# Routing work of the last sequence moved to earlier chunks, and a new pace for the closing row scatters

A Trainium2 kernel in raw Bass, reviewed for correctness before it was run.

## The reference

~~~python
import numpy as np
import jax
import jax.numpy as jnp
def _softmax(x, axis=-1):
    return jax.nn.softmax(x, axis=axis)
def _gelu(x):
    return jax.nn.gelu(x, approximate=True)
def _silu(x):
    return jax.nn.silu(x)
def _sigmoid(x):
    return jax.nn.sigmoid(x)
def _layernorm(x, axis=-1, eps=1e-05):
    m = jnp.mean(x, axis=axis, keepdims=True)
    v = jnp.var(x, axis=axis, keepdims=True)
    return (x - m) / jnp.sqrt(v + eps)
def _scatter_add(tgt, idx, src, axis=0):
    return tgt.at[idx].add(src)
def _segment_sum(src, seg, n):
    return jax.ops.segment_sum(src, seg, n)
kernel_name = 'mk_sandwich_d1_jaxref_r8_dd99a0'
def setup_inputs(seed: int=0):
    np.random.seed(seed)
    _w = jnp.asarray
    def _L0_attn_setup():
        import jax, jax.numpy as jnp
        import numpy as np
        B, T, HID = (2, 256, 128)
        H, HKV, D = (16, 4, 64)
        GLR = 16
        GATE_LOGIT_NORMALIZER = 16.0
        EPS = 1e-06
        def _gla(q, k, v, g):
            scale = q.shape[-1] ** (-0.5)
            qs = jnp.moveaxis(q * scale, 2, 0)
            ks_ = jnp.moveaxis(k, 2, 0)
            vs = jnp.moveaxis(v, 2, 0)
            gs = jnp.moveaxis(g, 2, 0)
            S0 = jnp.zeros(q.shape[:2] + (q.shape[-1], v.shape[-1]), q.dtype)
            def step(S, inp):
                qt, kt, vt, gt = inp
                S = jnp.exp(gt)[..., None] * S + kt[..., None] * vt[..., None, :]
                o = jnp.einsum('bhk,bhkv->bhv', qt, S)
                return (S, o)
            S, o = jax.lax.scan(step, S0, (qs, ks_, vs, gs))
            return (jnp.moveaxis(o, 0, 2), S)
        key = jax.random.key(seed)
        ks = jax.random.split(key, 8)
        w = lambda k, shape: jax.random.normal(k, shape, jnp.float32) * 0.02
        return dict(hidden_states=jax.random.normal(ks[0], (B, T, HID), jnp.float32), Wq=w(ks[1], (HID, H * D)), Wk=w(ks[2], (HID, HKV * D)), Wv=w(ks[3], (HID, HKV * D)), Wo=w(ks[4], (H * D, HID)), Wg1=w(ks[5], (HID, GLR)), Wg2=w(ks[6], (GLR, HKV * D)), bg2=jnp.zeros((HKV * D,), jnp.float32), g_norm_weight=jnp.ones((D,), jnp.float32))
    _L0_attn_in = _L0_attn_setup()
    def _L0_ffn_setup():
        import jax, jax.numpy as jnp
        import numpy as np
        TOP_K = 2
        NUM_EXPERTS = 8
        B, T, H, F = (4, 256, 128, 512)
        key = jax.random.key(seed)
        ks = jax.random.split(key, 6)
        s_in = 1.0 / np.sqrt(H)
        s_ff = 1.0 / np.sqrt(F)
        return {'x': jax.random.normal(ks[0], (B, T, H), dtype=jnp.float32), 'router_w': jax.random.normal(ks[1], (NUM_EXPERTS, H), dtype=jnp.float32) * s_in, 'router_b': jax.random.normal(ks[2], (NUM_EXPERTS,), dtype=jnp.float32) * 0.01, 'gate_w': jax.random.normal(ks[3], (NUM_EXPERTS, F, H), dtype=jnp.float32) * s_in, 'up_w': jax.random.normal(ks[4], (NUM_EXPERTS, F, H), dtype=jnp.float32) * s_in, 'down_w': jax.random.normal(ks[5], (NUM_EXPERTS, H, F), dtype=jnp.float32) * s_ff}
    _L0_ffn_in = _L0_ffn_setup()
    _d = {'L0_attn_hidden_states': _L0_attn_in['hidden_states'], 'L0_attn_Wq': _L0_attn_in['Wq'], 'L0_attn_Wk': _L0_attn_in['Wk'], 'L0_attn_Wv': _L0_attn_in['Wv'], 'L0_attn_Wo': _L0_attn_in['Wo'], 'L0_attn_Wg1': _L0_attn_in['Wg1'], 'L0_attn_Wg2': _L0_attn_in['Wg2'], 'L0_attn_bg2': _L0_attn_in['bg2'], 'L0_attn_g_norm_weight': _L0_attn_in['g_norm_weight'], 'L0_ffn_router_w': _L0_ffn_in['router_w'], 'L0_ffn_router_b': _L0_ffn_in['router_b'], 'L0_ffn_gate_w': _L0_ffn_in['gate_w'], 'L0_ffn_up_w': _L0_ffn_in['up_w'], 'L0_ffn_down_w': _L0_ffn_in['down_w']}
    _x0 = _d['L0_attn_hidden_states']
    _d['L0_attn_hidden_states'] = jax.random.normal(jax.random.fold_in(jax.random.key(seed), 1), (16, 512, 128), dtype=_x0.dtype)
    del _x0
    return _d
def reference(L0_attn_hidden_states, L0_attn_Wq, L0_attn_Wk, L0_attn_Wv, L0_attn_Wo, L0_attn_Wg1, L0_attn_Wg2, L0_attn_bg2, L0_attn_g_norm_weight, L0_ffn_router_w, L0_ffn_router_b, L0_ffn_gate_w, L0_ffn_up_w, L0_ffn_down_w):
    def _L0_attn_ref(hidden_states, Wq, Wk, Wv, Wo, Wg1, Wg2, bg2, g_norm_weight):
        import jax, jax.numpy as jnp
        import numpy as np
        B, T, HID = (2, 256, 128)
        H, HKV, D = (16, 4, 64)
        GLR = 16
        GATE_LOGIT_NORMALIZER = 16.0
        EPS = 1e-06
        def _gla(q, k, v, g):
            scale = q.shape[-1] ** (-0.5)
            qs = jnp.moveaxis(q * scale, 2, 0)
            ks_ = jnp.moveaxis(k, 2, 0)
            vs = jnp.moveaxis(v, 2, 0)
            gs = jnp.moveaxis(g, 2, 0)
            S0 = jnp.zeros(q.shape[:2] + (q.shape[-1], v.shape[-1]), q.dtype)
            def step(S, inp):
                qt, kt, vt, gt = inp
                S = jnp.exp(gt)[..., None] * S + kt[..., None] * vt[..., None, :]
                o = jnp.einsum('bhk,bhkv->bhv', qt, S)
                return (S, o)
            S, o = jax.lax.scan(step, S0, (qs, ks_, vs, gs))
            return (jnp.moveaxis(o, 0, 2), S)
        b, t, _ = hidden_states.shape
        split = lambda x, h: jnp.transpose(x.reshape(b, t, h, D), (0, 2, 1, 3))
        q = jax.nn.relu(split(hidden_states @ Wq, H))
        k = jax.nn.relu(split(hidden_states @ Wk, HKV))
        v = split(hidden_states @ Wv, HKV)
        gk = jax.nn.log_sigmoid(split(hidden_states @ Wg1 @ Wg2 + bg2, HKV)) / GATE_LOGIT_NORMALIZER
        rep = lambda x: jnp.repeat(x, H // HKV, axis=1)
        o, _ = _gla(q, rep(k), rep(v), rep(gk))
        o = jnp.transpose(o, (0, 2, 1, 3))
        var = jnp.mean(jnp.square(o), axis=-1, keepdims=True)
        o = g_norm_weight * (o * jax.lax.rsqrt(var + EPS))
        return o.reshape(b, t, H * D) @ Wo
    def _L0_ffn_ref(x, router_w, router_b, gate_w, up_w, down_w):
        import jax, jax.numpy as jnp
        import numpy as np
        TOP_K = 2
        NUM_EXPERTS = 8
        B, T, H, F = (4, 256, 128, 512)
        logits = jnp.einsum('bth,eh->bte', x, router_w) + router_b
        topv, topi = jax.lax.top_k(logits, TOP_K)
        gates = jax.nn.softmax(topv, axis=-1)
        def body(acc, inputs):
            e, gw, uw, dw = inputs
            w = jnp.sum(gates * (topi == e), axis=-1)
            h = jax.nn.silu(jnp.einsum('bth,fh->btf', x, gw)) * jnp.einsum('bth,fh->btf', x, uw)
            y = jnp.einsum('btf,hf->bth', h, dw)
            return (acc + y * w[..., None], None)
        init = jnp.zeros_like(x)
        xs = (jnp.arange(NUM_EXPERTS), gate_w, up_w, down_w)
        out, _ = jax.lax.scan(body, init, xs)
        return out
    x = L0_attn_hidden_states
    x = x + _layernorm(_L0_attn_ref(_layernorm(x, axis=-1), L0_attn_Wq, L0_attn_Wk, L0_attn_Wv, L0_attn_Wo, L0_attn_Wg1, L0_attn_Wg2, L0_attn_bg2, L0_attn_g_norm_weight), axis=-1)
    x = x + _layernorm(_L0_ffn_ref(_layernorm(x, axis=-1), L0_ffn_router_w, L0_ffn_router_b, L0_ffn_gate_w, L0_ffn_up_w, L0_ffn_down_w), axis=-1)
    return x
_drawn_inputs = setup_inputs
def setup_inputs(seed=0):
    import zlib
    import numpy as np
    out = dict(_drawn_inputs(seed))
    spreads = {'L0_attn_bg2': (0.0, 0.1), 'L0_attn_g_norm_weight': (1.0, 0.2)}
    factors = {'L0_attn_Wg1': 6.342, 'L0_attn_Wg2': 5.695}
    for name, (base, spread) in spreads.items():
        noise = np.random.default_rng([zlib.crc32(name.encode()), seed]).standard_normal(out[name].shape)
        drawn = base * np.exp(spread * noise) if base else spread * noise
        out[name] = jnp.asarray(drawn.astype(out[name].dtype))
    for name, factor in factors.items():
        out[name] = (out[name] * factor).astype(out[name].dtype)
    return out
~~~

## The kernel before

This version passed the check below.

Parts that the change does not touch are left out, as marked.

~~~python
from contextlib import ExitStack
import numpy as np
import concourse.bass as bass
from concourse import mybir
P = 128
F32 = mybir.dt.float32
U32 = mybir.dt.uint32
I32 = mybir.dt.int32
BF16 = mybir.dt.bfloat16
ALU = mybir.AluOpType
ACT = mybir.ActivationFunctionType
LOG_EXP = "natural_log_exp_and_others"
SILU = "silu_and_others"
AX = mybir.AxisListType.X
D = 64
C = 64
HID = 128
LOW = 16
PAIRS = 2
R = 4
E = 8
FF = 512
FB = FF // P
ROWS = 256
XW = HID + 2
NORM_EPS = 1e-6
LN_EPS = 1e-5
GATE_NORMALIZER = 16.0
C_IDENT, C_MASK, C_TRI, C_IOTA = 0, 128, 192, 320
C_EPS_HEAD, C_EPS_LN, C_BASE = 328, 329, 330
C_ONES = C_BASE + 8
C_GOAL = C_ONES + 8
C_PAD = C_GOAL + 8
PAD_ROWS = 6
TJ = 8
DEEP = 4
ACT_TILES = 6
LAST_LEAST = 3
C_BG = C_PAD + PAD_ROWS
C_GN = C_BG + PAIRS
C_RW = C_GN + 1
C_RB = C_RW + E
C_HALF = C_RB + E
C_LEAST = C_HALF + 2
C_END = C_LEAST + E
def build(nc, x, wq, wk, wv, wo, wg, wgate, wup, wdown, consts, out):
    S, L, _ = x.shape
    NC = L // C
    NT = L // P
    T = S * L
    CAP = T + ROWS
    TILES = 2 * T // ROWS + E - 1 + LAST_LEAST
    TC = T // P // TJ
    ctx = ExitStack()
    with ctx:
        def sb(name, shape, dt=F32):
            return ctx.enter_context(nc.sbuf_tensor(name, shape, dt))
        def ps(name, shape):
            return ctx.enter_context(nc.psum_tensor(name, shape, F32))
        def sem(name):
            return ctx.enter_context(nc.semaphore(name))
        xs_dram = nc.dram_tensor("expert_rows", (E * CAP + ROWS, XW), F32).ap()
        ys_dram = nc.dram_tensor("expert_out", (2 * T + ROWS, HID), F32).ap()
        x1_dram = nc.dram_tensor("after_attention", (T, HID), F32).ap()
# ... lines 65 to 120 left out
        x1 = sb("x1", [P, NT, HID])
        x1n = sb("x1n", [P, 2, NT, XW])
        x1nT = sb("x1nT", [P, NT, P])
        logit = sb("logit", [P, NT, E])
# ... lines 125 to 129 left out
        place = sb("place", [P, NT, E])
        base = sb("base", [P, E])
        placed = sb("placed", [P, 2, NT, E])
        rowf = sb("rowf", [P, 2, NT])
        rowi = sb("rowi", [P, 2, NT], U32)
        last_rowi = sb("last_rowi", [P, 2, NT], U32)
        diff = sb("diff", [P, NT])
# ... lines 137 to 146 left out
        cum_i = sb("cum_i", [P, E], U32)
        end_i = sb("end_i", [P, E], U32)
        xt = sb("xt", [P, 2, XW])
        tail_next = sb("tail_next", [P, 2, 2])
# ... lines 151 to 161 left out
        W = TJ * HID
# ... lines 163 to 180 left out
        UPTO = [4, NC - 1]
        merge_bank = [pW[:, 0:HID], pJ[0][:, 0:HID], pW[:, 0:HID], pW[:, 0:HID]]
        def gate_bank(j, p):
            return pO[p][:].rearrange("p k v -> p (k v)") if at_start(j) else pJ[0][:]
        def state_turn(n):
            c = n // 2 - 1 if n % 2 == 0 and n >= 2 else None
            return c
        block = ctx.enter_context(nc.Block())
# ... lines 189 to 279 left out
        place_ready = sem("place_ready")
        base_ready = sem("base_ready")
        placed_ready = sem("placed_ready")
        rowf_ready = sem("rowf_ready")
# ... lines 284 to 289 left out
        kept = sem("kept")
        scattered = sem("scattered")
        dve_step = sem("dve_step")
        counts_ready = sem("counts_ready")
        ends_ready = sem("ends_ready")
        tail_in = sem("tail_in")
        pad_out = sem("pad_out")
# ... lines 297 to 312 left out
        FIRST = 1
        WHOLE = range(NT)
        HALVES = [range(0, NT // 2), range(NT // 2, NT)]
# ... lines 316 to 325 left out
        FIRST_W = [(cst, consts), (wg_sb, wg)]
        KV_W = [(wk_sb, wk), (wv_sb, wv)]
        REST_W = [(wo_sb, wo)]
        BIG = [(wgate_sb, wgate), (wup_sb, wup), (wdown_sb, wdown)]
        ysum = ys_dram[0:2 * T].rearrange("(k p n m) h -> k n p (m h)", k=2, p=P, m=TJ)
        @block.sync
        def _(sp):
# ... lines 333 to 336 left out
            for dst, src in REST_W:
                sp.dma_start(dst[:], src).then_inc(rest_in, 16)
            for credited in (x1_ready, x1nT_ready, base_ready, x1_out, x1n_ready, h_ready,
                             y_ready, y_free, y_psum, xt_psum, tail_next_ready, tail_kept):
                sp.sem_inc(credited, FIRST)
            for dst, src in BIG:
                sp.dma_start(dst[:], src).then_inc(tail_in, 16)
            def sequence(i, ahead, last=False):
# ... lines 345 to 351 left out
                if last:
                    sp.dma_start(xs_dram[E * CAP:E * CAP + ROWS].rearrange("(p t) h -> p t h", p=P),
                                 zeros[:, 0:2, :]).then_inc(pad_out, 16)
                    sp.wait_ge(ends_ready, 1)
                    for e in range(E):
                        first = sp.value_load(end_i[0:1, e:e + 1], min_val=e * CAP, max_val=e * CAP + T - L)
                        sp.dma_start(xs_dram[bass.ds(first, PAD_ROWS * P)].rearrange("(p a) h -> p a h", p=P),
                                     zeros[:]).then_inc(pad_out, 16)
# ... lines 360 to 370 left out
            ends = [sp.value_load(cum_i[0:1, e:e + 1], min_val=e + 1, max_val=TILES) for e in range(E)]
            sp.wait_ge(scattered, 16 * 2 * NT * S)
            def load_rows(first):
                sp.dma_start(xt[:], xs_dram[bass.ds(first, ROWS)].rearrange("(t p) h -> p t h", p=P))\
                  .then_inc(xt_in, 16)
            def load_tile(e, t):
# ... lines 377 to 380 left out
                if e == 0:
                    load_rows(t * ROWS)
                else:
                    load_rows(nc.s_assert_within(
                        (t - ends[e - 1]) * ROWS + e * CAP, min_val=e * CAP, max_val=(e + 1) * CAP - ROWS,
                        skip_runtime_bounds_check_because="tile t of expert e lies in its own rows"))
            for e in range(E):
                with sp.Fori(0 if e == 0 else ends[e - 1], ends[e]) as t:
                    load_tile(e, t)
            total = ends[E - 1]
# ... lines 391 to 402 left out
            for n in range(TC):
                if n < TC - 1:
                    sp.wait_ge(c_res, 2 * n + 2)
                else:
                    sp.wait_ge(c_last, 2)
                sp.dma_start(ob[n], ya[n]).then_inc(c_out, 16)
            sp.wait_ge(c_out, TC * 16)
        @block.tensor
        def _(pe):
            mm, tr = nc.tensor.matmul, nc.tensor.transpose
            def norm_transposes(j, routed=False):
                pe.wait_ge(xn_ready, j * NT + NT)
                if routed:
                    pe.wait_ge(an_ready, (j - 1) * NT)
                for t in range(NT):
# ... lines 418 to 422 left out
            def gate_logits(j, p):
                if p == 0:
                    pe.wait_ge(xnT_ready, j + 1)
                elif not at_start(j):
                    pe.wait_ge(relz_ready, j * 2 + 1)
                mm(gate_bank(j, p), w12_sb[:, p, :], xnT[:], start=True, stop=True).then_inc(z_psum, 1)
            def project_keys(j, routed=False):
                if not at_start(j):
                    pe.wait_ge(relz_ready, j * 2 + 2)
                if not at_start(j):
                    pe.wait_ge(an_ready, j * NT - 2)
                for p in range(PAIRS):
                    if p == 1 and routed:
                        pe.wait_ge(base_ready, FIRST + j - 1)
                    mm(pJ[p][:], wk_sb[:, p, :], xnT[:], start=True, stop=True).then_inc(k_psum, 1)
            def project_values(j):
                if not at_start(j):
                    pe.wait_ge(a_ready, j * NC)
                for g in range(NT // 2):
# ... lines 442 to 452 left out
            def project_queries(j, turns=range(PAIRS * R)):
                for b in turns:
                    if b < 2:
                        pe.wait_ge(v_ready, j * 8 + 4 * b + 4)
                    elif b < 4:
                        pe.wait_ge(k_ready, j * 2 + b - 1)
                    else:
                        pe.wait_ge(q_ready, j * 8 + b - 3)
                    mm(four[b % 4][:], wq_sb[:, b // R, b % R, :], xnT[:],
# ... lines 462 to 473 left out
            def scores(i, c):
                if c >= 2:
                    pe.wait_ge(a_ready, i * NC + c)
                else:
                    pe.wait_ge(q_ready, i * 8 + 8)
                settle(pe)
# ... lines 480 to 486 left out
            def outputs(i, c):
                pe.wait_ge(a_ready, i * NC + c + 1)
                if c >= 2:
                    pe.wait_ge(on_ready, i * NC + c - 1)
                else:
                    pe.wait_ge(raw_ready, i * (NC - 1) + NC - 1)
                if c > 0:
# ... lines 494 to 513 left out
            def merge_heads(i, t, more):
                pe.wait_ge(ot_ready, i * NC + 2 * t + 2)
                if t == 1 and more:
                    pe.wait_ge(relz_ready, i * 2 + 4)
                elif t == 2:
                    pe.wait_ge(an_ready, i * NT + 1)
                elif t == 3:
                    pe.wait_ge(an_ready, i * NT + 3)
                elif t == 0 and more:
                    pe.wait_ge(xnT_ready, i + 2)
                elif t == 0:
                    pe.wait_ge(an_ready, i * NT)
                for b in range(PAIRS * R):
                    last = mm(merge_bank[t], oT[:, t % 2, b, :, :].rearrange("p a c -> p (a c)"), wo_sb[:, b, :],
                              start=(b == 0), stop=(b == PAIRS * R - 1))
                last.then_inc(w_psum, 1)
            def chunks(i, more, routed):
                scores(i, 0)
                for c in range(NC):
                    outputs(i, c)
                    if more and c == 2:
                        norm_transposes(i + 1, routed)
                    if c % 2 == 0 and c + 2 < NC:
                        scores(i, c + 2)
                    if c in (3, 5, 7):
                        merge_heads(i, (c - 3) // 2, more)
                    if c > 0:
                        out_transposes(i, c - 1)
                    if more and c in (2, 3):
                        gate_logits(i + 1, c - 2)
                    if routed and c == 2:
                        router_transposes(i - 1, i - 1, x1n)
                    if routed and c == 4:
                        logits(i - 1)
                    if routed and c == 5:
                        ranks(i - 1)
            def router_transposes(i, n, rows, tiles=WHOLE):
                pe.wait_ge(x1n_ready, FIRST + i * NT + tiles[-1] + 1)
                for t in tiles:
                    last = tr(pJ[1][:, t * P:(t + 1) * P], rows[:, 0, t, 0:HID], ident)
                last.then_inc(x1nT_psum, 1)
            def logits(n, tiles=WHOLE):
                pe.wait_ge(x1nT_ready, FIRST + n + 1)
                for t in tiles:
                    last = mm(pJ[1][:, t * E:(t + 1) * E], x1nT[:, t, :], rw_sb, start=True, stop=True)
                last.then_inc(logit_psum, 1)
            def ranks(n, tiles=WHOLE):
                pe.wait_ge(both_ready, n + 1)
                for t in tiles:
                    o = pJ[1][:, t * E:(t + 1) * E]
                    for u in range(tiles[0], t):
                        mm(o, ones[:], both[:, u, :], start=(u == tiles[0]), stop=False)
                    mm(o, tri[:], both[:, t, :], start=(t == tiles[0]), stop=True)
                for u in tiles:
                    last = mm(pJ[1][:, NT * E:(NT + 1) * E], ones[:], both[:, u, :],
                              start=(u == tiles[0]), stop=(u == tiles[-1]))
                last.then_inc(rank_psum, 1)
            def keep_busy(count, bank):
                for n in range(count):
                    mm(bank[:, 0:256], blank[:, 0:P], blank[:], start=True, stop=True)
            pe.wait_ge(blank_made, 1)
            keep_busy(20, pJ[1])
            pe.wait_ge(first_in, 16 * len(FIRST_W))
            gate_weights()
            keep_busy(4, pJ[1])
            norm_transposes(0)
            keep_busy(6, pJ[1])
# ... lines 581 to 594 left out
            pe.wait_ge(const_made, 5)
            def turn(i, routed):
                chunks(i, True, routed)
                project_keys(i + 1, routed)
                out_transposes(i, NC - 1)
                project_values(i + 1)
# ... lines 601 to 607 left out
            chunks(S - 1, False, True)
            pe.wait_ge(base_ready, FIRST + S - 1)
            router_transposes(S - 1, S - 1, last_rows, HALVES[0])
            out_transposes(S - 1, NC - 1)
            logits(S - 1, HALVES[0])
            merge_heads(S - 1, NT - 1, False)
            ranks(S - 1, HALVES[0])
            pe.wait_ge(base_ready, FIRST + S)
            router_transposes(S - 1, S, last_rows, HALVES[1])
            logits(S, HALVES[1])
# ... lines 618 to 630 left out
            for e in range(E):
                with pe.Fori(0 if e == 0 else ends[e - 1], ends[e]) as t:
                    pe.wait_ge(xt_ready, t + 1)
                    for f in range(FB):
# ... lines 635 to 673 left out
        def _(act):
# ... lines 675 to 688 left out
            def gate_abs(j, p):
                if not at_start(j):
                    act.wait_ge(run_ready, j * 2 - 1 + p)
                act.wait_ge(z_psum, j * 2 + p + 1)
# ... lines 693 to 738 left out
            def out_T(i, c):
                act.wait_ge(ot_psum, i * NC + c + 1)
                a(oT[:, (c // 2) % 2, :, c % 2, :], pT[:].rearrange("p (b c) -> p b c", c=C), ACT.Copy,
                  scale=gn_sb[:, 0:1]).then_inc(ot_ready, 1)
            def merged_rstd(i, t):
                act.wait_ge(w_stat, (i * NT + t) * 2 + 2)
                a(lnv[:, 1, t:t + 1], mv[:, 1, t, 1:2], ACT.Ln, bias=eps(C_EPS_LN)).then_inc(w_lnv, 1)
                act.wait_ge(w_lnv, i * NT + t + 1)
                a(rstd[:, 1, t:t + 1], lnv[:, 1, t:t + 1], ACT.Exp, scale=-0.5).then_inc(w_rstd, 1)
            def chunks(i, more, routed):
                for c in range(NC):
                    squares(i, c)
                    if more and c == 0:
                        norm_rstd(i + 1)
                    if routed and c == 1:
                        router_rstd(i - 1, i - 1)
                    if more and c == 2:
                        norm_T(i + 1)
                    if c in (4, 6):
                        merged_rstd(i, (c - 4) // 2)
                    if more and c == 4:
                        gate_exp(i + 1, 1)
                    if more and c == 7:
                        key_decays(i + 1, 1)
                    if not more and c == 7:
                        router_rstd(i, i, HALVES[0])
                    head_scale(i, c)
                    if c > 0:
                        out_T(i, c - 1)
                    if more and c == 2:
                        gates(i + 1, 0)
                        gate_logs(i + 1, 0)
                    if routed and c == 3:
                        router_T(i - 1)
                    if more and c == 3:
                        gates(i + 1, 1)
                    if more and c == 4:
                        gate_log(i + 1, 1)
                        decays(i + 1, 0)
                    if routed and c == 5:
                        router_exp(i - 1)
                    if c == 7:
                        merged_rstd(i, 2)
                    if more and c == 7:
                        query_decays(i + 1, 1)
                        steps_of(i + 1)
            def router_rstd(i, n, tiles=WHOLE):
                part = slice(tiles[0], tiles[-1] + 1)
                act.wait_ge(r_aggr, i * NT + tiles[-1] + 1)
                a(lnv[:, 2, part], mv[:, 2, part, 1], ACT.Ln, bias=eps(C_EPS_LN)).then_inc(r_lnv, 1)
                act.wait_ge(r_lnv, n + 1)
                a(rstd[:, 2, part], lnv[:, 2, part], ACT.Exp, scale=-0.5).then_inc(r_rstd, 1)
            def router_T(n, tiles=WHOLE):
                act.wait_ge(x1nT_psum, n + 1)
                a(x1nT[:, tiles[0]:tiles[-1] + 1, :].rearrange("p t j -> p (t j)"),
                  pJ[1][:, tiles[0] * P:(tiles[-1] + 1) * P], ACT.Copy).then_inc(x1nT_ready, 1)
            def router_exp(n, tiles=WHOLE):
                part = slice(tiles[0], tiles[-1] + 1)
                act.wait_ge(diff_ready, n + 1)
                a(ediff[:, part], diff[:, part], ACT.Exp).then_inc(ediff_ready, 1)
            def copy_last_rows(tiles):
                part = slice(tiles[0], tiles[-1] + 1)
                act.wait_ge(x1n_ready, FIRST + (S - 1) * NT + tiles[-1] + 1)
                a(last_rows[:, 1, part, 0:HID], last_rows[:, 0, part, 0:HID], ACT.Copy).then_inc(last_copied, 1)
            for dst, src in FIRST_W:
                act.dma_start(dst[:], src).then_inc(first_in, 16)
            act.preload_act_table_set(LOG_EXP)
            act.wait_ge(first_in, 16 * len(FIRST_W))
            norm_rstd(0)
            norm_T(0)
            act.wait_ge(nbg2_made, 1)
            for p in range(PAIRS):
# ... lines 811 to 818 left out
            act.wait_ge(rest_in, 16 * len(REST_W))
            def turn(i, routed):
                chunks(i, True, routed)
                out_T(i, NC - 1)
                values(i + 1)
# ... lines 824 to 846 left out
            def tile(t, fetch=None):
# ... lines 848 to 852 left out
                a(xtT[:], pT[:, 0:ROWS], ACT.Copy).then_inc(xt_ready, 1)
                if fetch is not None:
                    fetch()
                act.wait_ge(y_psum, FIRST + t + 1)
# ... lines 857 to 895 left out
        def _(dve):
            v = nc.vector
            def norm_stats(j):
                dve.wait_ge(xa_in, j * 16 + 16)
                if not at_start(j):
                    dve.wait_ge(xn_ready, j * NT)
                for t in range(NT):
# ... lines 903 to 939 left out
            def state(j, c):
# ... lines 941 to 943 left out
                if c == 0:
                    v.tensor_copy(S_raw[:, 0, :, :], came).then_inc(raw_ready, 1)
                else:
                    dve.wait_ge(raw_ready, j * (NC - 1) + c)
                    for p in range(PAIRS):
# ... lines 949 to 952 left out
            def queries_and_states(j, merging):
                if merging is not None:
                    merged_stats(merging, NT - 1)
                    state(j, 0)
                    state(j, 1)
                    merged_apply(merging, NT - 1)
                for b in range(PAIRS * R):
                    query(j, b)
                    if merging is None and b == 1:
                        state(j, 0)
                        state(j, 1)
                    c = b + 2 if merging is not None else b
                    if 2 <= c < NC - 1:
                        state(j, c)
# ... lines 967 to 980 left out
                    last_norm(i, HALVES[0])
                dve.wait_ge(rs_ready, i * NC + c + 1)
                v.tensor_tensor(
                    on[:, c % 2, :, :].rearrange("p k (h d) -> p (k h) d", d=D),
                    pO[c % 2][:].rearrange("p k (h d) -> p (k h) d", d=D),
                    wide(rs[:, c % 2, :].unsqueeze(2), P, 8, D), ALU.mult).then_inc(on_ready, 1)
            def merged(i, t):
                merged_stats(i, t)
                merged_apply(i, t)
            def merged_stats(i, t):
                n = i * NT + t
                dve.wait_ge(w_psum, n + 1)
                v.bn_stats(st[:, 1, t, :], merge_bank[t]).then_inc(w_stat, 1)
                dve.wait_ge(w_stat, n * 2 + 1)
                settle(dve)
                v.bn_aggr(mv[:, 1, t, :], st[:, 1, t, :]).then_inc(w_stat, 1)
            def merged_apply(i, t):
                dve.wait_ge(w_rstd, i * NT + t + 1)
                dve.wait_ge(x1_ready, FIRST + i * NT)
                v.tensor_scalar(an[:, t, :], merge_bank[t], mv[:, 1, t, 0:1], rstd[:, 1, t:t + 1],
                                ALU.subtract, ALU.mult).then_inc(an_ready, 1)
            def chunks(i, more, routed):
                mask(i, 0)
                mask(i, 1)
                if more:
                    norm_stats(i + 1)
                for c in range(NC):
                    head_norm(i, c, not more)
                    if routed and c == 0:
                        router_stats(i - 1)
                    if more and c in (3, 5):
                        gate_scan(i + 1, (c - 3) // 2)
                    if routed and c == 4:
                        choose(i - 1, i - 1)
                    if routed and c == 6:
                        if more:
                            weigh(i - 1, x1n[:])
                            next_goals(i - 1)
                        places(i - 1, rowi)
                        if not more:
                            dve.wait_ge(base_ready, FIRST + i)
                            v.tensor_copy(end_i[:], base[:]).then_inc(ends_ready, 1)
                            weigh(i - 1, x1n[:])
                            next_goals(i - 1)
                    if c in (3, 5, 7):
                        merged_stats(i, (c - 3) // 2)
                    if more and c == 7:
                        dve.wait_ge(mid_ready, i * (NC - 1) + NC - 1)
                        gate_steps(i + 1)
                    if c in (4, 6, 7):
                        merged_apply(i, (4, 6, 7).index(c))
                        if not more:
                            last_residual((4, 6, 7).index(c))
                    if not more and c == 6:
                        router_stats(i, HALVES[0])
            def router_stats(i, tiles=WHOLE):
                dve.wait_ge(x1_ready, FIRST + i * NT + tiles[-1] + 1)
                if tiles[0] == 0:
                    dve.wait_ge(x1n_ready, FIRST + i * NT)
                for t in tiles:
                    v.bn_stats(st[:, 2, t, :], x1[:, t, :]).then_inc(r_stat, 1)
                dve.wait_ge(r_stat, i * NT + tiles[-1] + 1)
                settle(dve)
                for t in tiles:
                    v.bn_aggr(mv[:, 2, t, :], st[:, 2, t, :]).then_inc(r_aggr, 1)
            def last_residual(t):
                dve.wait_ge(an_ready, (S - 1) * NT + t + 1)
                dve.wait_ge(xr_in, (S - 1) * 16 + 16)
                if t == 0:
                    dve.wait_ge(x1_out, FIRST + (S - 1) * 16)
                    dve.wait_ge(x1n_ready, FIRST + (S - 1) * NT)
                v.tensor_tensor(x1[:, t, :], an[:, t, :], xr[:, t, :], ALU.add).then_inc(x1_ready, 1)
            def last_norm(n, tiles):
                dve.wait_ge(r_rstd, n + 1)
                for t in tiles:
                    v.tensor_scalar(last_rows[:, 0, t, 0:HID], x1[:, t, :], mv[:, 2, t, 0:1], rstd[:, 2, t:t + 1],
                                    ALU.subtract, ALU.mult).then_inc(x1n_ready, 1)
            def choose(i, n, tiles=WHOLE):
# ... lines 1059 to 1082 left out
                for k in range(2):
                    v.tensor_tensor(later[:, k, part], top_f[:, part, k], top_f[:, part, 1 - k], ALU.is_gt)\
                        .then_inc(later_ready, 1)
            def weigh(n, rows, tiles=WHOLE):
                part = slice(tiles[0], tiles[-1] + 1)
                dve.wait_ge(ediff_ready, n + 1)
# ... lines 1089 to 1098 left out
                v.tensor_copy(rows[:, :, part, HID], gts[:, :, part]).then_inc(tail_ready, 1)
            def next_goals(n):
                dve.wait_ge(tail_ready, n * 2 + 2)
                v.tensor_scalar(goal[:], goal[:], float(L), None, ALU.add).then_inc(goal_ready, 1)
            def places(n, rows_at, tiles=WHOLE):
                part = slice(tiles[0], tiles[-1] + 1)
                m = len(tiles)
                dve.wait_ge(rank_psum, n + 1)
                dve.wait_ge(base_ready, FIRST + n)
                v.tensor_tensor(place[:, part, :],
                                pJ[1][:, tiles[0] * E:(tiles[-1] + 1) * E].rearrange("p (t e) -> p t e", e=E),
                                wide(base[:].unsqueeze(1), P, m, E), ALU.add).then_inc(place_ready, 1)
                dve.wait_ge(place_ready, n + 1)
                v.tensor_tensor(base[:], base[:], pJ[1][:, NT * E:(NT + 1) * E], ALU.add).then_inc(base_ready, 1)
                v.tensor_tensor(placed[:, :, part, :], pick[:, :, part, :],
                                wide(place[:, part, :].unsqueeze(1), P, 2, m, E), ALU.mult).then_inc(placed_ready, 1)
# ... lines 1115 to 1128 left out
            v.memset(ones[:], 1.0).then_inc(const_made, 1)
            v.tensor_copy(base[:], cst[:, C_BASE:C_BASE + E]).then_inc(const_made, 1)
            v.tensor_copy(goal[:].rearrange("p k t -> p (k t)"), cst[:, C_GOAL:C_GOAL + 8]).then_inc(const_made, 1)
            dve.wait_ge(zeros_made, 1)
# ... lines 1133 to 1148 left out
            dve.wait_ge(rest_in, 16 * len(REST_W))
            def turn(i, routed):
                chunks(i, True, routed)
                keys(i + 1)
                key_rows(i + 1)
# ... lines 1154 to 1159 left out
            merged_stats(S - 1, NT - 1)
            places(S - 1, last_rowi, HALVES[0])
            merged_apply(S - 1, NT - 1)
            last_residual(NT - 1)
            router_stats(S - 1, HALVES[1])
            weigh(S - 1, last_rows, HALVES[0])
            last_norm(S, HALVES[1])
            choose(S - 1, S, HALVES[1])
            weigh(S, last_rows, HALVES[1])
            places(S, last_rowi, HALVES[1])
            steps = [0]
            def link(ins):
                steps[0] += 1
                ins.then_inc(dve_step, 1)
                dve.wait_ge(dve_step, steps[0])
            dve.wait_ge(base_ready, FIRST + S + 1)
            link(v.tensor_tensor(cnt[:], base[:], cst[:, C_BASE:C_BASE + E], ALU.subtract))
            link(v.tensor_scalar(cnt[:], cnt[:], float(ROWS - 1), None, ALU.add))
            link(v.tensor_copy(cnt_i[:], cnt[:]))
# ... lines 1179 to 1227 left out
            for half in (1, 0):
                cols = slice(half * W // 2, half * W // 2 + W // 2)
                dve.wait_ge(c_norm, n * ACT_TILES + (ACT_TILES - NT if half else ACT_TILES))
                dve.wait_ge(c_norm_v, (n + 1) * (TJ - ACT_TILES))
                v.tensor_tensor(ya[n][:, cols], ya[n][:, cols], rest[:, cols], ALU.add).then_inc(c_last, 1)
        @block.gpsimd
        def _(pool):
            g = nc.gpsimd
            def norm_apply(j):
                pool.wait_ge(xn_rstd, j + 1)
                settle(pool)
                if not at_start(j):
                    pool.wait_ge(xnT_psum, j)
                    settle(pool)
# ... lines 1242 to 1250 left out
            def gate_relative(j, p):
                pool.wait_ge(run_ready, j * 2 + p + 1)
                settle(pool)
                if not at_start(j):
                    pool.wait_ge(decay_ready, j * 4 - 2 + 2 * p)
                    settle(pool)
# ... lines 1257 to 1260 left out
            def router_norm(i):
                pool.wait_ge(r_rstd, i + 1)
                settle(pool)
                for t in range(NT):
                    g.tensor_scalar(x1n[:, 0, t, 0:HID], x1[:, t, :], mv[:, 2, t, 0:1], rstd[:, 2, t:t + 1],
                                    ALU.subtract, ALU.mult).then_inc(x1n_ready, 1)
            def mids(j, merging=None, after={}):
# ... lines 1268 to 1274 left out
                for c in range(NC - 1):
                    pool.wait_ge(raw_ready, j * (NC - 1) + c + 1)
                    settle(pool)
                    g.tensor_tensor(S_mid[:, c + 1, :, :].rearrange("p a (h v) -> p a h v", h=2),
                                    wide(S_raw[:, c, :, :].unsqueeze(2), P, PAIRS, 2, D),
                                    wide(own_step[:, :, c, :].unsqueeze(3), P, PAIRS, 2, D), ALU.mult)\
                        .then_inc(mid_ready, 1)
                    if c == 1 and merging is not None:
                        residual(merging, NT - 1)
                    if c in after:
                        scatter(*after[c])
            def residual(i, t):
                pool.wait_ge(an_ready, i * NT + t + 1)
                settle(pool)
                pool.wait_ge(xr_in, i * 16 + 16)
                settle(pool)
                if t == 0:
                    pool.wait_ge(x1_out, FIRST + i * 16)
                    settle(pool)
                    pool.wait_ge(x1n_ready, FIRST + i * NT)
                    settle(pool)
                g.tensor_tensor(x1[:, t, :], an[:, t, :], xr[:, t, :], ALU.add).then_inc(x1_ready, 1)
            def copy_rows(i):
                pool.wait_ge(x1n_ready, FIRST + i * NT + NT)
                settle(pool)
                g.tensor_copy(x1n[:, 1, :, 0:HID], x1n[:, 0, :, 0:HID]).then_inc(copied, 1)
                pool.wait_ge(copied, i + 1)
                settle(pool)
            def ready_to_scatter(i):
                pool.wait_ge(tail_ready, i * 2 + 2)
                settle(pool)
                pool.wait_ge(rowi_ready, i + 1)
                settle(pool)
            def scatter(t, k):
                g.indirect_dma_start(out=xs_dram, in_=x1n[:, k, t, :], in_offset=None,
                                     out_offset=bass.IndirectOffsetOnAxis(ap=rowi[:, k, t:t + 1], axis=0))\
                    .then_inc(scattered, 16)
            def scatter_last(n, tiles):
                pool.wait_ge(tail_ready, (S - 1 + n) * 2 + 2)
                settle(pool)
                pool.wait_ge(last_copied, n + 1)
                settle(pool)
                pool.wait_ge(rowi_ready, S + n)
                settle(pool)
                for t in tiles:
                    for k in range(2):
                        g.indirect_dma_start(out=xs_dram, in_=last_rows[:, k, t, :], in_offset=None,
                                             out_offset=bass.IndirectOffsetOnAxis(ap=last_rowi[:, k, t:t + 1], axis=0))\
                            .then_inc(scattered, 16)
            def scattered_all(i):
                pool.wait_ge(scattered, (i + 1) * (16 * 2 * NT))
                settle(pool)
            g.memset(blank[:], 0.0).then_inc(blank_made, 1)
            g.memset(in_chunk[:], 1.0).then_inc(scan_made, 1)
            pool.wait_ge(scan_made, 1)
            settle(pool)
            g.memset(in_chunk[:].rearrange("p (n c) -> p n c", c=C)[:, :, 0:1], 0.0).then_inc(scan_made, 1)
            g.memset(vJ[:], 0.0).then_inc(vJ_zero, 1)
            g.memset(zeros[:], 0.0).then_inc(zeros_made, 1)
            mids(0)
            def turn(i, routed, more):
                if more:
                    norm_apply(i + 1)
                if routed:
                    if not at_start(i - 1):
                        scattered_all(i - 2)
                    router_norm(i - 1)
                    copy_rows(i - 1)
                if more:
                    gate_sum(i + 1, 0)
                    gate_relative(i + 1, 0)
                    gate_sum(i + 1, 1)
                if more:
                    residual(i, 0)
                    gate_relative(i + 1, 1)
                    residual(i, 1)
                if routed:
                    ready_to_scatter(i - 1)
                    for n in range(2):
                        scatter(0, n)
                if more:
                    residual(i, 2)
                if routed:
                    for n in range(2):
                        scatter(1, n)
            turn(0, False, True)
            mids(1, 0)
            def turn_and_mids(i):
                turn(i, True, True)
                mids(i + 1, i, {2: (2, 0), 3: (2, 1), 4: (3, 0), 5: (3, 1)})
            turn_and_mids(1)
            with pool.Fori(2, S - 1) as i:
                turn_and_mids(i)
            turn(S - 1, True, False)
            for t in range(2, NT):
                for n in range(2):
                    scatter(t, n)
            pool.wait_ge(pad_out, 16 * (E + 1))
            for n, tiles in enumerate(HALVES):
                scatter_last(n, tiles)
            pool.wait_ge(counts_ready, 1)
            total = pool.value_load(cum_i[0:1, E - 1:E], min_val=E, max_val=TILES)
            with pool.Fori(0, total) as t:
                pool.wait_ge(y_ready, FIRST + t * 2 + 2)
                settle(pool)
                for k in range(2):
                    g.indirect_dma_start(
                        out=ys_dram, in_=y[:, k, :], in_offset=None,
                        out_offset=bass.IndirectOffsetOnAxis(ap=tail[:, k, 1:2].bitcast(U32), axis=0))\
                        .then_inc(y_out, 16)
                pool.wait_ge(y_out, t * 32 + 32)
                pool.sem_inc(y_free, 1)
            def offsets(n):
                pool.wait_ge(c_rstd, n + 1)
                settle(pool)
                if n >= DEEP:
                    pool.wait_ge(c_norm, (n - DEEP + 1) * ACT_TILES)
                    settle(pool)
                g.tensor_tensor(tmr[:, n % 2, :], tmv[:, n % DEEP, :, 0], trs[:, n % DEEP, :], ALU.mult)\
                    .then_inc(c_mr, 1)
                pool.wait_ge(c_mr, n + 1)
                settle(pool)
                g.tensor_scalar(toff[:, n % DEEP, :], tmr[:, n % 2, :], -1.0, None, ALU.mult).then_inc(c_off, 1)
            def residuals(n):
                for half in (1, 0):
                    cols = slice(half * W // 2, half * W // 2 + W // 2)
                    pool.wait_ge(c_norm, n * ACT_TILES + (ACT_TILES - NT if half else ACT_TILES))
                    settle(pool)
                    if half == 1:
# ... lines 1404 to 1414 left out
def kernel(**inputs):
# ... lines 1416 to 1422 left out
    c[:, C_MASK:C_MASK + C] = np.tile(np.triu(np.ones((C, C))), (2, 1))
# ... lines 1424 to 1430 left out
    c[:, C_GOAL:C_GOAL + 8] = np.arange(P)[:, None] + np.tile(np.arange(4) * P, 2)
# ... lines 1432 to 1452 left out
    args = [nc.dram_tensor(n, a.shape, F32, kind="ExternalInput").ap() for n, a in arrays.items()]
    out = nc.dram_tensor("out", x.shape, F32, kind="ExternalOutput").ap()
# ... lines 1455 to 1458 left out
~~~

## The change

In the last sequence no next sequence is being prepared, so the router work of the previous sequence can run sooner. The change moves transposed-row copies, logits, ranks, expert choice, exponentials and placement one or two chunks earlier when `more` is false, which makes `end_i` and the scatter rows available sooner. On the GpSimd queue the closing scatters are issued through `two_in_flight`, which waits on `scattered` before each one so that only a couple of indirect DMAs are outstanding at a time.

~~~diff
--- before.py
+++ after.py
@@ -542,11 +542,11 @@
                     if more and c in (2, 3):
                         gate_logits(i + 1, c - 2)
                     if routed and c == 2:
                         router_transposes(i - 1, i - 1, x1n)
-                    if routed and c == 4:
+                    if routed and c == (4 if more else 3):
                         logits(i - 1)
-                    if routed and c == 5:
+                    if routed and c == (5 if more else 4):
                         ranks(i - 1)
             def router_transposes(i, n, rows, tiles=WHOLE):
                 pe.wait_ge(x1n_ready, FIRST + i * NT + tiles[-1] + 1)
                 for t in tiles:
@@ -767,16 +767,16 @@
                         out_T(i, c - 1)
                     if more and c == 2:
                         gates(i + 1, 0)
                         gate_logs(i + 1, 0)
-                    if routed and c == 3:
+                    if routed and c == (3 if more else 2):
                         router_T(i - 1)
                     if more and c == 3:
                         gates(i + 1, 1)
                     if more and c == 4:
                         gate_log(i + 1, 1)
                         decays(i + 1, 0)
-                    if routed and c == 5:
+                    if routed and c == (5 if more else 4):
                         router_exp(i - 1)
                     if c == 7:
                         merged_rstd(i, 2)
                     if more and c == 7:
@@ -1009,20 +1009,20 @@
                     if routed and c == 0:
                         router_stats(i - 1)
                     if more and c in (3, 5):
                         gate_scan(i + 1, (c - 3) // 2)
-                    if routed and c == 4:
+                    if routed and c == (4 if more else 3):
                         choose(i - 1, i - 1)
-                    if routed and c == 6:
-                        if more:
-                            weigh(i - 1, x1n[:])
-                            next_goals(i - 1)
+                    if routed and more and c == 6:
+                        weigh(i - 1, x1n[:])
+                        next_goals(i - 1)
                         places(i - 1, rowi)
-                        if not more:
-                            dve.wait_ge(base_ready, FIRST + i)
-                            v.tensor_copy(end_i[:], base[:]).then_inc(ends_ready, 1)
-                            weigh(i - 1, x1n[:])
-                            next_goals(i - 1)
+                    if routed and not more and c == 4:
+                        places(i - 1, rowi)
+                        dve.wait_ge(base_ready, FIRST + i)
+                        v.tensor_copy(end_i[:], base[:]).then_inc(ends_ready, 1)
+                        weigh(i - 1, x1n[:])
+                        next_goals(i - 1)
                     if c in (3, 5, 7):
                         merged_stats(i, (c - 3) // 2)
                     if more and c == 7:
                         dve.wait_ge(mid_ready, i * (NC - 1) + NC - 1)
@@ -1317,8 +1317,9 @@
                 pool.wait_ge(rowi_ready, S + n)
                 settle(pool)
                 for t in tiles:
                     for k in range(2):
+                        two_in_flight((S - 1) * 2 * NT + 2 * t + k)
                         g.indirect_dma_start(out=xs_dram, in_=last_rows[:, k, t, :], in_offset=None,
                                              out_offset=bass.IndirectOffsetOnAxis(ap=last_rowi[:, k, t:t + 1], axis=0))\
                             .then_inc(scattered, 16)
             def scattered_all(i):
@@ -1353,9 +1354,9 @@
                     for n in range(2):
                         scatter(0, n)
                 if more:
                     residual(i, 2)
-                if routed:
+                if routed and more:
                     for n in range(2):
                         scatter(1, n)
             turn(0, False, True)
             mids(1, 0)
@@ -1365,11 +1366,14 @@
             turn_and_mids(1)
             with pool.Fori(2, S - 1) as i:
                 turn_and_mids(i)
             turn(S - 1, True, False)
-            for t in range(2, NT):
-                for n in range(2):
-                    scatter(t, n)
+            def two_in_flight(issued):
+                pool.wait_ge(scattered, 16 * (issued - 1))
+                settle(pool)
+            for n in range(2, 2 * NT):
+                two_in_flight((S - 2) * 2 * NT + n)
+                scatter(n // 2, n % 2)
             pool.wait_ge(pad_out, 16 * (E + 1))
             for n, tiles in enumerate(HALVES):
                 scatter_last(n, tiles)
             pool.wait_ge(counts_ready, 1)
~~~

## The check

The check is the build for the chip, then a run in the instruction-level simulator with its race detector on. The run must end, and the outputs must be finite and agree with the reference within bounds. The ways it can end:

A. it passes
B. a data race: two accesses to the same memory (SBUF, PSUM or DRAM) that nothing orders, a PSUM bank conflict among them
C. a semaphore race: a wait that different increments can meet, or an increment or clear that is not ordered with a wait and can change what the wait sees
D. deadlock or hang: instructions wait on each other for ever, whether the build finds the cycle, the simulator stops, or the run times out
E. NaN or inf turns up in an output or on the way
F. wrong values: finite, but they differ from the reference by more than the check allows
G. a read of memory that was never written or still holds another tile's data, or an access out of bounds
H. the build refuses the kernel: no space, an operand or instruction that the hardware rules do not allow, or a check of the builder such as low-precision accumulation
I. the chip stops the program with an error

## The review, before the run

Sizes: S = 16, L = 512, NT = 4, NC = 8, E = 8. Each routed sequence issues 2·NT = 8 scatters. The moved code runs once, at i = 15 with `more` false.

**Engine order in the last chunk loop**
- PE at c=2 ends with `router_transposes`. ACT at c=2 now ends with `router_T`, after `out_T(i, 1)`. PE has already issued the transposes for that `out_T`, so no cycle forms.
- `router_transposes` needs `x1n_ready` from GpSimd. That needs `r_rstd` from ACT at c=1 and stats from DVE at c=0, all earlier.
- PE `logits` at c=3 waits for `x1nT_ready` from ACT at c=2. The PE work before it needs `on_ready` up to chunk 2 and `ot_ready` up to chunk 1, both already produced.
- DVE `choose` at c=3 waits on those logits. PE `ranks` at c=4 waits for `both_ready` from that `choose`.
- ACT `router_exp` at c=4 waits for `diff_ready` from c=3. `merged_rstd(i, 0)` earlier in ACT's c=4 needs `merged_stats(i, 0)`, which follows `choose` in DVE's c=3. This is safe.
- DVE `places` at c=4 waits for `rank_psum`, and `weigh` waits for `ediff_ready` from ACT's c=4. Neither producer needs later DVE work.

**PSUM**
- `pJ[1]` passes from transposes to `router_T` (`x1nT_psum`), to logits (`x1nT_ready`), to `choose` (`logit_psum`), to ranks (`both_ready`), to `places` (`rank_psum`). The next transposes wait `base_ready, FIRST + S - 1`, which follows the last read in `places`. No new tenant appears between, because key projection and query projection do not run here.

**Buffers**
- `rowi` and `x1n` are rewritten only after `scattered_all(i - 2)`, through `router_norm` and the chain above.
- `end_i` is copied after `base_ready, FIRST + i`, which is exactly the increment from `places(14)`.
- Pad writes begin at `end_i`. Sequence 14's scatters land below it, and the last scatters wait for `pad_out`. The old version already overlapped pads with sequence 14's scatters.
- `two_in_flight` is bound before `scatter_last` is called. `turn` drops `scatter(1, n)` for the last trip and the new loop from n=2 to 7 restores it. The total is 15·8 + 8 = 128 scatters, which SP's `16 * 2 * NT * S` expects.

**The semaphore `scattered`: least trust**
- The visible DMA waits elsewhere cover everything issued on their semaphore. `scattered_all` waits for all scatters so far, `y_out` for both of a trip, and `pad_out` for all nine.
- The new wait does not. At n=2, 112 + 2 = 114 scatters have been issued, and the wait is `16 * (114 - 1)` = 1808. The last full join was at 112·16 = 1792, so #113 and #114 may both be in flight.
- The missing 16 may come from #113, from #114, or from a mixture of engine increments of both. Nothing in the program orders the two completions.
- The same holds at each later step. At n=3, 115 are issued and the wait is 16·114. In `scatter_last` the first wait is 16·119 with 120 issued.
- The Trainium skill's page "DMA: Bandwidth & Descriptors" says issue order does not give completion order, and asks for one semaphore per in-flight slot because a later DMA's increments can fill an earlier one's count.
- No buffer is reused on the strength of this wait, so values would be right. It is still a wait that different increments can satisfy, which the race detector looks for. It passes only if the detector treats DMAs from one GpSimd queue as completing in order, and no visible line shows that it does.

**Numerics and shapes**
- No operand, shape or dtype changes, and the arithmetic is the same.

Chances: A 30%, B 5%, C 56%, D 4%, E 1%, F 1%, G 1%, H 1%, I 1%.

Forecast: C

## The result

The version failed with a semaphore race.

~~~text
SemaphoreRace: Pool (I-4766) waits for semaphore $216 scattered >= 1824, which can be met by Pool (I-4759) (incremented it to 1824) and also by Pool (I-4764) (incremented it to 1840): on hardware the wait may pass after either.
~~~

## The repair

A later version passed the same check. Against the failing version:

~~~diff
--- before.py
+++ after.py
@@ -283,18 +283,19 @@
         rowf_ready = sem("rowf_ready")
         rowi_ready = sem("rowi_ready")
         diff_ready = sem("diff_ready")
         ediff_ready = sem("ediff_ready")
         den_ready = sem("den_ready")
         g1_ready = sem("g1_ready")
         g2_ready = sem("g2_ready")
         kept = sem("kept")
         scattered = sem("scattered")
+        late = [sem(f"late{n}") for n in range(2)]
         dve_step = sem("dve_step")
         counts_ready = sem("counts_ready")
         ends_ready = sem("ends_ready")
         tail_in = sem("tail_in")
         pad_out = sem("pad_out")
         xt_in = sem("xt_in")
         xt_psum = sem("xt_psum")
         xt_ready = sem("xt_ready")
         up_psum = sem("up_psum")
@@ -363,19 +364,21 @@
             sp.wait_ge(xn_ready, NT)
             sp.dma_start(xa[:], seq(xv, 1)).then_inc(xa_in, 16)
             sequence(0, True)
             with sp.Fori(1, S - 2) as i:
                 sequence(i, True)
             sequence(S - 2, False)
             sequence(S - 1, False, True)
             sp.wait_ge(counts_ready, 1)
             ends = [sp.value_load(cum_i[0:1, e:e + 1], min_val=e + 1, max_val=TILES) for e in range(E)]
-            sp.wait_ge(scattered, 16 * 2 * NT * S)
+            sp.wait_ge(scattered, 16 * 2 * NT * (S - 2))
+            for k in range(2):
+                sp.wait_ge(late[k], 16 * 2 * NT)
             def load_rows(first):
                 sp.dma_start(xt[:], xs_dram[bass.ds(first, ROWS)].rearrange("(t p) h -> p t h", p=P))\
                   .then_inc(xt_in, 16)
             def load_tile(e, t):
                 sp.wait_ge(xt_psum, FIRST + t)
                 settle(sp)
                 sp.wait_ge(tail_next_ready, FIRST + t)
                 settle(sp)
                 if e == 0:
@@ -1299,35 +1302,36 @@
                 settle(pool)
                 g.tensor_copy(x1n[:, 1, :, 0:HID], x1n[:, 0, :, 0:HID]).then_inc(copied, 1)
                 pool.wait_ge(copied, i + 1)
                 settle(pool)
             def ready_to_scatter(i):
                 pool.wait_ge(tail_ready, i * 2 + 2)
                 settle(pool)
                 pool.wait_ge(rowi_ready, i + 1)
                 settle(pool)
-            def scatter(t, k):
+            def scatter(t, k, landed=scattered):
                 g.indirect_dma_start(out=xs_dram, in_=x1n[:, k, t, :], in_offset=None,
                                      out_offset=bass.IndirectOffsetOnAxis(ap=rowi[:, k, t:t + 1], axis=0))\
-                    .then_inc(scattered, 16)
+                    .then_inc(landed, 16)
             def scatter_last(n, tiles):
                 pool.wait_ge(tail_ready, (S - 1 + n) * 2 + 2)
                 settle(pool)
                 pool.wait_ge(last_copied, n + 1)
                 settle(pool)
                 pool.wait_ge(rowi_ready, S + n)
                 settle(pool)
                 for t in tiles:
                     for k in range(2):
-                        two_in_flight((S - 1) * 2 * NT + 2 * t + k)
+                        pool.wait_ge(late[k], (NT + t) * 16)
+                        settle(pool)
                         g.indirect_dma_start(out=xs_dram, in_=last_rows[:, k, t, :], in_offset=None,
                                              out_offset=bass.IndirectOffsetOnAxis(ap=last_rowi[:, k, t:t + 1], axis=0))\
-                            .then_inc(scattered, 16)
+                            .then_inc(late[k], 16)
             def scattered_all(i):
                 pool.wait_ge(scattered, (i + 1) * (16 * 2 * NT))
                 settle(pool)
             g.memset(blank[:], 0.0).then_inc(blank_made, 1)
             g.memset(in_chunk[:], 1.0).then_inc(scan_made, 1)
             pool.wait_ge(scan_made, 1)
             settle(pool)
             g.memset(in_chunk[:].rearrange("p (n c) -> p n c", c=C)[:, :, 0:1], 0.0).then_inc(scan_made, 1)
             g.memset(vJ[:], 0.0).then_inc(vJ_zero, 1)
@@ -1345,40 +1349,41 @@
                     gate_sum(i + 1, 0)
                     gate_relative(i + 1, 0)
                     gate_sum(i + 1, 1)
                 if more:
                     residual(i, 0)
                     gate_relative(i + 1, 1)
                     residual(i, 1)
                 if routed:
                     ready_to_scatter(i - 1)
+                if routed and more:
                     for n in range(2):
                         scatter(0, n)
                 if more:
                     residual(i, 2)
                 if routed and more:
                     for n in range(2):
                         scatter(1, n)
             turn(0, False, True)
             mids(1, 0)
             def turn_and_mids(i):
                 turn(i, True, True)
                 mids(i + 1, i, {2: (2, 0), 3: (2, 1), 4: (3, 0), 5: (3, 1)})
             turn_and_mids(1)
             with pool.Fori(2, S - 1) as i:
                 turn_and_mids(i)
             turn(S - 1, True, False)
-            def two_in_flight(issued):
-                pool.wait_ge(scattered, 16 * (issued - 1))
-                settle(pool)
-            for n in range(2, 2 * NT):
-                two_in_flight((S - 2) * 2 * NT + n)
-                scatter(n // 2, n % 2)
+            for t in range(NT):
+                for k in range(2):
+                    if t > 0:
+                        pool.wait_ge(late[k], t * 16)
+                        settle(pool)
+                    scatter(t, k, late[k])
             pool.wait_ge(pad_out, 16 * (E + 1))
             for n, tiles in enumerate(HALVES):
                 scatter_last(n, tiles)
             pool.wait_ge(counts_ready, 1)
             total = pool.value_load(cum_i[0:1, E - 1:E], min_val=E, max_val=TILES)
             with pool.Fori(0, total) as t:
                 pool.wait_ge(y_ready, FIRST + t * 2 + 2)
                 settle(pool)
                 for k in range(2):
~~~

## Which parts matter

Each of these was run through the same check:

- only the part of the repair at lines 292 to 292 (from `dve_step = sem("dve_step")`) of the failing version: failed with a semaphore race, as before
- only the part of the repair at lines 1308 to 1311 (from `def scatter(t, k):`) of the failing version: failed with a semaphore race, as before
- only the part of the repair at lines 1354 to 1354 (from `for n in range(2):`) of the failing version: deadlocked ("DeadlockException: Deadlock detected! / simulate(): machine quiescent with 11 timeline(s) still parked — deadlock: /   core 0 I-1697: parked on DeviceAcquire { device: Engine { engine: PE, component: WAIT_STAGE }, role: OTHER, parts: DeviceParts { mask: 65535, mode: 0 } }")
- the repair without its part at lines 372 to 372 (from `sp.wait_ge(scattered, 16 * 2 * NT * S)`) of the failing version: deadlocked ("DeadlockException: Deadlock detected! / simulate(): machine quiescent with 11 timeline(s) still parked — deadlock: /   core 0 I-1697: parked on DeviceAcquire { device: Engine { engine: PE, component: WAIT_STAGE }, role: OTHER, parts: DeviceParts { mask: 65535, mode: 0 } }")
- the repair without its part at lines 1354 to 1354 (from `for n in range(2):`) of the failing version: failed with a data race ("RaceCondition: Single-core race (core 0) / WRITE(expert_rows) without proper synchronization with prior op WRITE(expert_rows) that updates scattered to 1824, but this WRITE only waited on scattered >= 1808. Both are SDMA packets (numbered per (queue, engine) ring, over the whole run, in the order their producers registered them): prior is packet #113 on SWDGE queue 0 (qPoolDynamic) engine 0; current is packet #115 on SWDGE queue 0 (qPoolDynamic) engine 0: same ring (engine 0), but no packet from #113 up to (not including) #115 carries DMB or WB, and a bi")
- the repair without its part at lines 1370 to 1375 (from `def two_in_flight(issued):`) of the failing version: deadlocked ("DeadlockException: Deadlock detected! / simulate(): machine quiescent with 11 timeline(s) still parked — deadlock: /   core 0 I-1699: parked on DeviceAcquire { device: Engine { engine: PE, component: WAIT_STAGE }, role: OTHER, parts: DeviceParts { mask: 65535, mode: 0 } }")

## Why

The cause is the wait in `two_in_flight`:

`pool.wait_ge(scattered, 16 * (issued - 1))`

It asks for all but one of the scatters issued so far, on the one semaphore that every scatter increments. It is meant to say that only the newest may be outstanding. A sum cannot say which scatter is missing.

With S = 16 and NT = 4, sequences 0 to 13 issue 14 · 8 = 112 scatters, which bring `scattered` to 1792. `scattered_all(13)` in the last turn waits for exactly that. The rest follows in Pool order:

- `turn(S - 1, True, False)` issues `scatter(0, 0)` and `scatter(0, 1)`, numbers 113 and 114. They bring the sum to 1808 and 1824.
- At n = 2 the loop waits for 16 · 113 = 1808, then issues `scatter(1, 0)`, number 115, which brings the sum to 1840.
- At n = 3 it waits for 16 · 114 = 1824.

That last wait matches the message. The increment to 1824 belongs to number 114 and the one to 1840 to number 115. Both may be in flight. If 115 lands first, its 16 fill the place of 114 and the wait passes with 114 unlanded. The remaining calls, those in `scatter_last` included, have the same form.

The repair gives the closing scatters two semaphores, `late[0]` and `late[1]`, one per k. Before `scatter(t, k, late[k])` exactly t scatters have been issued on `late[k]`, and the wait is for `t * 16`. In `scatter_last` the wait is `(NT + t) * 16` with NT + t issued. Each wait now covers everything issued on its semaphore, so only one state meets it, and at most two scatters are still outstanding. This cures the race and keeps the pacing.

The other parts make that change consistent:

- The new semaphores alone, or the `landed=scattered` parameter alone, leave the race as before. They only enable the change.
- `if routed and more:` takes the first two scatters of sequence 14 off `scattered`. Without it they are issued twice, once on `scattered` and again on `late`, and the run reports a write-write race on `expert_rows`. Alone it deadlocks: `scattered` stops at 1792 and the wait at n = 2 for 1808 is never met.
- Without the new Pool loop the same wait for 1808 remains, and that run deadlocks too.
- Without the SP change, SP waits for 16 · 128 = 2048 on a semaphore that stops at 1792, and the run deadlocks. With it, SP waits for 1792 and for 128 on each `late[k]`, which is eight scatters each.
- The changed lines in `scatter_last` were not run separately. They are needed: the repair removes the `two_in_flight` that they called, and if those scatters still incremented `scattered`, `late[k]` would stop at 64.

The router work moved to earlier chunks is untouched by the repair and has no part in the fault.

Three things stay open. The wait at n = 2 has the same shape, yet the tool names the one at n = 3. The data-race message credits the later write with `scattered >= 1808`, which no printed Pool wait in that variant requests, so the checker seems to order number 113 by a rule not shown. The need for pacing is also not shown: the earlier version passed with no such waits between these scatters. Removing the pacing altogether would be smaller; not run.

## On a chip

The early pass is possible on a chip: the Trainium skill's page "DMA: Bandwidth & Descriptors" says that a later DMA's increments can fill an earlier one's count when both share a semaphore. From the code shown it would loosen the limit of two in flight rather than spoil values, since no source buffer is seen to be rewritten on the strength of these waits and SP waits for all 2048 before it reads `xs_dram`. Whether exceeding that limit does harm is not shown.

## The review in hindsight

The review forecast C and was right. The deciding step was to compare each wait on `scattered` with the number of scatters issued by then. It separated the full joins (`scattered_all`, `y_out`, `pad_out`) from the new wait, which leaves one DMA out. Its line "At n=3, 115 are issued and the wait is 16·114" is the very wait that the tool named, 1824.

It left open whether the checker treats DMAs from one GpSimd queue as completing in order. The reported race answers that for numbers 114 and 115, and the data-race message from a partial repair says that its two writes, on the same ring with no barrier between them, are not ordered.

One detail does not show in the tool's report. The review worked n = 2 as the first exposed wait, on the ground that numbers 113 and 114 may both be in flight. The tool passed over that wait, and nothing printed explains why. The forecast did not depend on it.

## What to carry to other kernels

When a change throttles DMAs with a wait on a shared semaphore, write the number issued so far beside the number awaited. If the wait asks for less than everything issued and a DMA that it leaves out may be in flight beside one that it counts, different increments can meet it. To keep N in flight, use N semaphores in rotation, each awaited in full before its next DMA. When increments move to another semaphore, recount every waiter on the old one, because a forgotten total can deadlock.
